# A change to a kernel

A Trainium2 kernel in Tile for eight cores. Each change is traced through the code before it is run; then its result is given, and at the end why.

## The reference

~~~python
import numpy as np
import jax
import jax.numpy as jnp
def _softmax(x, axis=-1):
    return jax.nn.softmax(x, axis=axis)
def _gelu(x):
    return jax.nn.gelu(x, approximate=True)
def _silu(x):
    return jax.nn.silu(x)
def _sigmoid(x):
    return jax.nn.sigmoid(x)
def _layernorm(x, axis=-1, eps=1e-05):
    m = jnp.mean(x, axis=axis, keepdims=True)
    v = jnp.var(x, axis=axis, keepdims=True)
    return (x - m) / jnp.sqrt(v + eps)
def _scatter_add(tgt, idx, src, axis=0):
    return tgt.at[idx].add(src)
def _segment_sum(src, seg, n):
    return jax.ops.segment_sum(src, seg, n)
kernel_name = 'mk_xattn_ffn_d1_seqx_r2_02179f'
def setup_float32(seed: int=0):
    np.random.seed(seed)
    _w = jnp.asarray
    def _rec_inputs():
        import jax
        import jax.numpy as jnp
        _rk = jax.random.key(0)
        x = -0.0003929 + 0.9999 * jax.random.normal(jax.random.fold_in(_rk, 1), (32, 512, 512), jnp.float32)
        _lenS = 512 - jax.random.randint(jax.random.fold_in(_rk, 7), (32,), 0, max(1, 512 // 4) + 1, jnp.int32)
        _lenS2 = 512 - jax.random.randint(jax.random.fold_in(_rk, 8), (32,), 0, max(1, 512 // 4) + 1, jnp.int32)
        _ctx_1024P = jax.random.normal(jax.random.fold_in(_rk, 11), (32, 16, 512), jnp.float32)
        _ctx_1024c = jax.random.dirichlet(jax.random.fold_in(_rk, 511), 0.3 * jnp.ones((16,), jnp.float32), (32, 512))
        _ctx_1024t = jnp.einsum('bsk,bkd->bsd', _ctx_1024c, _ctx_1024P)
        _ctx_1024t = _ctx_1024t * jax.lax.rsqrt(jnp.mean(jnp.square(_ctx_1024t)) + 1e-12) * 0.953939
        ctx_1024 = 2.81802e-05 + 1.00001 * (_ctx_1024t + 0.3 * jax.random.normal(jax.random.fold_in(_rk, 611), (32, 512, 512), jnp.float32))
        return (x, ctx_1024)
    x, ctx_1024 = _rec_inputs()
    def _L0_xattn_setup():
        import jax, jax.numpy as jnp
        import numpy as np
        D = 512
        key = jax.random.key(0)
        ks = jax.random.split(key, 9)
        B, Nq, Nk = (8, 1024, 1024)
        s = 1.0 / np.sqrt(D)
        return {'query': jax.random.normal(ks[0], (B, Nq, D), jnp.float32), 'key': jax.random.normal(ks[1], (B, Nk, D), jnp.float32), 'value': jax.random.normal(ks[2], (B, Nk, D), jnp.float32), 'Wq': jax.random.uniform(ks[3], (D, D), jnp.float32, -s, s), 'bq': jax.random.uniform(ks[4], (D,), jnp.float32, -s, s), 'Wk': jax.random.uniform(ks[5], (D, D), jnp.float32, -s, s), 'bk': jax.random.uniform(ks[6], (D,), jnp.float32, -s, s), 'Wv': jax.random.uniform(ks[7], (D, D), jnp.float32, -s, s), 'bv': jax.random.uniform(ks[8], (D,), jnp.float32, -s, s)}
    _L0_xattn_all = _L0_xattn_setup()
    _L0_xattn_in = {k: v for k, v in _L0_xattn_all.items() if k in ('Wq', 'bq', 'Wk', 'bk', 'Wv', 'bv')}
    del _L0_xattn_all
    def _L0_ffn_setup():
        import jax, jax.numpy as jnp
        import numpy as np
        ALPHA = 1.0
        key = jax.random.key(0)
        ks = jax.random.split(key, 7)
        B, S, IN, OUT = (8, 4096, 512, 512)
        RANK, DDIM, UDIM = (4, 100, 50)
        return {'hidden_states': jax.random.normal(ks[0], (B, S, IN), dtype=jnp.float32), 'W': jax.random.normal(ks[1], (OUT, IN), dtype=jnp.float32) * 0.02, 'b': jax.random.normal(ks[2], (OUT,), dtype=jnp.float32) * 0.02, 'lora_down': jax.random.normal(ks[3], (RANK, DDIM), dtype=jnp.float32) * 0.1, 'lora_up': jax.random.normal(ks[4], (UDIM, RANK), dtype=jnp.float32) * 0.1, 'down_aux': jax.random.normal(ks[5], (DDIM, IN), dtype=jnp.float32) * 0.03, 'up_aux': jax.random.normal(ks[6], (OUT, UDIM), dtype=jnp.float32) * 0.03}
    _L0_ffn_all = _L0_ffn_setup()
    _L0_ffn_in = {k: v for k, v in _L0_ffn_all.items() if k in ('W', 'b', 'lora_down', 'lora_up', 'down_aux', 'up_aux')}
    del _L0_ffn_all
    return {'x': x, 'ctx_1024': ctx_1024, 'L0_xattn_Wq': _L0_xattn_in['Wq'], 'L0_xattn_bq': _L0_xattn_in['bq'], 'L0_xattn_Wk': _L0_xattn_in['Wk'], 'L0_xattn_bk': _L0_xattn_in['bk'], 'L0_xattn_Wv': _L0_xattn_in['Wv'], 'L0_xattn_bv': _L0_xattn_in['bv'], 'L0_ffn_W': _L0_ffn_in['W'], 'L0_ffn_b': _L0_ffn_in['b'], 'L0_ffn_lora_down': _L0_ffn_in['lora_down'], 'L0_ffn_lora_up': _L0_ffn_in['lora_up'], 'L0_ffn_down_aux': _L0_ffn_in['down_aux'], 'L0_ffn_up_aux': _L0_ffn_in['up_aux']}
def reference_float32(x, ctx_1024, L0_xattn_Wq, L0_xattn_bq, L0_xattn_Wk, L0_xattn_bk, L0_xattn_Wv, L0_xattn_bv, L0_ffn_W, L0_ffn_b, L0_ffn_lora_down, L0_ffn_lora_up, L0_ffn_down_aux, L0_ffn_up_aux):
    import jax
    import jax.numpy as jnp
    def _L0_xattn_ref(query, key, value, Wq, bq, Wk, bk, Wv, bv):
        import jax, jax.numpy as jnp
        import numpy as np
        D = 512
        q = jnp.einsum('bnd,ed->bne', query, Wq) + bq
        k = jnp.einsum('bnd,ed->bne', key, Wk) + bk
        v = jnp.einsum('bnd,ed->bne', value, Wv) + bv
        scores = jnp.einsum('bqd,bkd->bqk', q, k)
        attn = jax.nn.softmax(scores, axis=-1)
        return jnp.einsum('bqk,bkd->bqd', attn, v)
    def _L0_ffn_ref(hidden_states, W, b, lora_down, lora_up, down_aux, up_aux):
        import jax, jax.numpy as jnp
        import numpy as np
        ALPHA = 1.0
        lilora_weight = up_aux @ (lora_up @ (lora_down @ down_aux))
        base = jnp.einsum('bsi,oi->bso', hidden_states, W) + b
        delta = jnp.einsum('bsi,oi->bso', hidden_states, lilora_weight)
        return base + ALPHA * delta
    x = x + _L0_xattn_ref(_layernorm(x, axis=-1), ctx_1024, ctx_1024, L0_xattn_Wq, L0_xattn_bq, L0_xattn_Wk, L0_xattn_bk, L0_xattn_Wv, L0_xattn_bv)
    x = x + _L0_ffn_ref(_layernorm(x, axis=-1), L0_ffn_W, L0_ffn_b, L0_ffn_lora_down, L0_ffn_lora_up, L0_ffn_down_aux, L0_ffn_up_aux)
    return x
_drawn_inputs = setup_float32
def setup_float32(seed=0):
    import zlib
    import numpy as np
    out = dict(_drawn_inputs(seed))
    spreads = {}
    factors = {'L0_xattn_bk': 8.0,
     'L0_xattn_bv': 2.705,
     'L0_ffn_b': 3.658,
     'L0_ffn_lora_up': 2.779,
     'L0_ffn_up_aux': 2.762}
    for name, (base, spread) in spreads.items():
        noise = np.random.default_rng([zlib.crc32(name.encode()), seed]).standard_normal(out[name].shape)
        drawn = base * np.exp(spread * noise) if base else spread * noise
        out[name] = jnp.asarray(drawn.astype(out[name].dtype))
    for name, factor in factors.items():
        out[name] = (out[name] * factor).astype(out[name].dtype)
    return out
def setup_inputs():
    return {k: jnp.asarray(v).astype(jnp.bfloat16) for k, v in setup_float32(0).items()}
def reference(**inputs):
    out = reference_float32(**{k: v.astype(jnp.float32) for k, v in inputs.items()})
    return jax.tree.map(lambda v: v.astype(jnp.bfloat16), out)
~~~

## The kernel

This version passes the check below.

~~~python
from concourse import mybir
from concourse.bass import MemoryType
from concourse.libnrt import PhysicalAddress, logical_to_physical_core_id
from concourse.masks import make_identity
from concourse.replica_groups import get_dma_mask_from_physical
P = 128
D = 512
T = 4
NB = 4
EPS = 1e-5
BF = mybir.dt.bfloat16
F32 = mybir.dt.float32
ALU = mybir.AluOpType
ACTF = mybir.ActivationFunctionType
AX = mybir.AxisListType.X
GROUP = [list(range(8))]
def input_shard_spec():
    sh = (("core_a", "core_b", "hbm"), None, None)
    return {"x": sh, "ctx_1024": sh}
def kernel(tc, ins, outs):
    nc = tc.nc
    x, ctx = ins["x"], ins["ctx_1024"]
    V, S, PE, G = nc.vector, nc.scalar, nc.tensor, nc.gpsimd
    outv = outs[0].rearrange("(r b) (t p) d -> b t p r d", b=NB, p=P)
    def tiled(ap):
        return ap.rearrange("(t p) d -> p t d", p=P)
    with (
        tc.sbuf_pool(name="const", bufs=1) as cst,
        tc.tile_pool(name="dr", bufs=1, space=MemoryType.DRAM) as dr,
        tc.sbuf_pool(name="work", bufs=2) as wk,
        tc.sbuf_pool(name="small", bufs=4) as sm,
        tc.psum_pool(name="mm", bufs=6) as pmm,
        tc.psum_pool(name="tp", bufs=2) as ptp,
    ):
        recv_d = dr.tile([2, 7, P, T * D], BF, name="recv_d")
        recv = cst.tile([P, 7, 2, T * D], BF, name="recv")
        xs = [cst.tile([P, T, D], BF, name=f"x{b}") for b in range(NB)]
        xb = [cst.tile([P, T, D], BF, name=f"xb{b}") for b in range(NB)]
        cs = [wk.tile([P, T, D], BF, name="cs") for b in range(NB)]
        wq = cst.tile([P, T, D], BF, name="wq")
        wkk = cst.tile([P, T, D], BF, name="wkk")
        wvT = cst.tile([P, T, D], BF, name="wvT")
        wvn = cst.tile([P, T, D], BF, name="wvn")
        wfn = cst.tile([P, T, D], BF, name="wfn")
        m_sb = cst.tile([P, T, D], BF, name="m_sb")
        wfT = cst.tile([P, T, D], BF, name="wfT")
        ident = cst.tile([P, P], BF, name="ident")
        bv_bc = cst.tile([P, D], BF, name="bv_bc")
        b_bc = cst.tile([P, D], BF, name="b_bc")
        bq_c = cst.tile([P, T], BF, name="bq_c")
        c_col = cst.tile([P, T], F32, name="c_col")
        ldT = cst.tile([100, 4], BF, name="ldT")
        lup = cst.tile([50, 4], BF, name="lup")
        dax = cst.tile([100, D], BF, name="dax")
        uax = cst.tile([P, T, 50], BF, name="uax")
        uaxT = cst.tile([50, D], BF, name="uaxT")
        t1 = cst.tile([4, D], BF, name="t1")
        t2 = cst.tile([4, D], BF, name="t2")
        eps_c = cst.tile([P, 1], F32, name="eps_c")
        junk = cst.tile([P, D], BF, name="junk")
        S.preload_act_table_set("natural_log_exp_and_others")
        wqv, wkv = tiled(ins["L0_xattn_Wq"]), tiled(ins["L0_xattn_Wk"])
        V.memset(junk[:], 0.0)
        for h in (0, 2):
            nc.sync.dma_start(wq[:, h:h + 2, :], wqv[:, h:h + 2, :])
            nc.sync.dma_start(wkk[:, h:h + 2, :], wkv[:, h:h + 2, :])
        nc.sync.dma_start(cs[0][:], tiled(ctx[0]))
        nc.sync.dma_start(wvn[:], tiled(ins["L0_xattn_Wv"]))
        nc.sync.dma_start(xs[0][:], tiled(x[0]))
        with nc.allow_non_contiguous_dma(reason="small"):
            nc.sync.dma_start(bq_c[:], ins["L0_xattn_bq"].rearrange("(t p) -> p t", p=P))
            nc.sync.dma_start(ldT[:], ins["L0_ffn_lora_down"].rearrange("r d -> d r"))
        nc.sync.dma_start(dax[:], ins["L0_ffn_down_aux"][:])
        nc.sync.dma_start(lup[:], ins["L0_ffn_lora_up"][:])
        nc.sync.dma_start(uax[:], tiled(ins["L0_ffn_up_aux"]))
        nc.sync.dma_start(wfn[:], tiled(ins["L0_ffn_W"]))
        nc.sync.dma_start(cs[1][:], tiled(ctx[1]))
        nc.sync.dma_start(xs[1][:], tiled(x[1]))
        nc.sync.dma_start(bv_bc[:], ins["L0_xattn_bv"][:].partition_broadcast(P))
        nc.sync.dma_start(b_bc[:], ins["L0_ffn_b"][:].partition_broadcast(P))
        for b in range(2, NB):
            nc.sync.dma_start(cs[b][:], tiled(ctx[b]))
            nc.sync.dma_start(xs[b][:], tiled(x[b]))
        V.memset(eps_c[:], EPS)
        make_identity(nc, ident[:])
        for b in range(NB):
            for t in range(T):
                G.tensor_add(xb[b][:, t, :], xs[b][:, t, :], bv_bc[:])
        def land(b, s):
            return recv_d[b, s] if b < 2 else recv[:, s, b - 2, :]
        def center_rows(dst, src):
            st = sm.tile([P, 6], F32, name="stw")
            mv = sm.tile([P, 2], F32, name="mvw")
            V.bn_stats(st[:], src)
            V.bn_aggr(mv[:], st[:])
            V.tensor_scalar(dst, src, mv[:, 0:1], None, ALU.subtract)
        def prep_m():
            pss = [pmm.tile([P, D], F32, name="mm") for _ in range(T)]
            for e in range(T):
                for dt in range(T):
                    PE.matmul(pss[dt][:], wq[:, e, dt * P:(dt + 1) * P], wkk[:, e, :], start=e == 0, stop=e == T - 1)
            for dt in range(T):
                if dt % 2:
                    V.tensor_copy(m_sb[:, dt, :], pss[dt][:])
                else:
                    S.copy(m_sb[:, dt, :], pss[dt][:])
            ps = pmm.tile([P, D], F32, name="mm")
            for dt in range(T):
                for e in range(T):
                    PE.matmul(ps[:, dt:dt + 1], wkk[:, e, dt * P:(dt + 1) * P], bq_c[:, e:e + 1], start=e == 0, stop=e == T - 1)
            V.tensor_copy(c_col[:], ps[:, 0:T])
        def warm():
            ps = pmm.tile([P, D], F32, name="mm")
            for _ in range(7):
                PE.matmul(ps[:], junk[:, 0:P], junk[:], start=True, stop=True)
        def u_f0():
            tp = ptp.tile([P, 2, T, P], BF, name="tp")
            for t in range(T):
                PE.transpose(tp[0:50, 0, t, :], uax[:, t, :], ident[:])
            S.copy(uaxT[:].rearrange("p (t n) -> p t n", t=T), tp[0:50, 0, :, :])
            ps = pmm.tile([P, D], F32, name="mm")
            PE.matmul(ps[0:4, :], ldT[:], dax[:], start=True, stop=True)
            S.copy(t1[:], ps[0:4, :])
        def u_f1():
            ps = pmm.tile([P, D], F32, name="mm")
            PE.matmul(ps[0:4, :], lup[:], uaxT[:], start=True, stop=True)
            S.copy(t2[:], ps[0:4, :])
        def u_fw(t):
            ps = pmm.tile([P, D], F32, name="mm")
            PE.matmul(ps[:], t2[:, t * P:(t + 1) * P], t1[:], start=True, stop=True)
            we = wk.tile([P, D], F32, name="we")
            V.tensor_add(we[:], ps[:], wfn[:, t, :])
            center_rows(wq[:, t, :], we[:])
        def transpose_pair(dst, src, t0, eng):
            tp = ptp.tile([P, 2, T, P], BF, name="tp")
            for j in range(2):
                for k in range(T):
                    PE.transpose(tp[:, j, k, :], src[:, t0 + j, k * P:(k + 1) * P], ident[:])
            o = dst[:, :, t0 * P:(t0 + 2) * P].rearrange("p k (j n) -> p j k n", j=2)
            if eng is V:
                V.tensor_copy(o, tp[:])
            else:
                S.copy(o, tp[:])
        def transpose_tile(dst, src, t):
            tp = ptp.tile([P, T, P], BF, name="tp")
            for k in range(T):
                PE.transpose(tp[:, k, :], src[:, t, k * P:(k + 1) * P], ident[:])
            S.copy(dst[:, :, t * P:(t + 1) * P], tp[:])
        def stats1(b):
            mv = sm.tile([P, T, 2], F32, name="mva")
            for t in range(T):
                st = sm.tile([P, 6], F32, name="sta")
                V.bn_stats(st[:], xs[b][:, t, :])
                V.bn_aggr(mv[:, t, :], st[:])
            rstd = sm.tile([P, T], F32, name="rstda")
            S.activation(rstd[:], mv[:, :, 1], ACTF.Ln, bias=eps_c[:])
            S.activation(rstd[:], rstd[:], ACTF.Exp, scale=-0.5)
            xn = wk.tile([P, T, D], BF, name="xn", bufs=1)
            for t in range(T):
                V.tensor_scalar(xn[:, t, :], xs[b][:, t, :], mv[:, t, 0:1], rstd[:, t:t + 1], ALU.subtract, ALU.mult)
            return xn
        st_b = [dict() for _ in range(NB)]
        def u_ln(b):
            st_b[b]["xn"] = stats1(b)
        def u_ct(b, t0):
            if t0 == 0:
                st_b[b]["cT"] = wk.tile([P, T, D], BF, name="cT")
            transpose_pair(st_b[b]["cT"], cs[b], t0, S if t0 else V)
        def u_xt(b, t0):
            if t0 == 0:
                st_b[b]["xT"] = wk.tile([P, T, D], BF, name="xT")
            transpose_pair(st_b[b]["xT"], st_b[b]["xn"], t0, S if t0 else V)
        def u_v(b, t):
            if t == 0:
                st_b[b]["v"] = wk.tile([P, T, D], BF, name="v")
            ps = mm4(st_b[b]["cT"], t, wvT)
            S.copy(st_b[b]["v"][:, t, :], ps[:])
        def u_q(b, e):
            if e == 0:
                st_b[b]["qT"] = wk.tile([P, T, D], BF, name="qT")
            ps = mm4(m_sb, e, st_b[b]["xT"])
            V.tensor_scalar(st_b[b]["qT"][:, e, :], ps[:], c_col[:, e:e + 1], None, ALU.add)
        def mm4(lhs, t, rhs):
            ps = pmm.tile([P, D], F32, name="mm")
            for k in range(T):
                PE.matmul(ps[:], lhs[:, k, t * P:(t + 1) * P], rhs[:, k, :], start=k == 0, stop=k == T - 1)
            return ps
        def u_s(b, t):
            d = st_b[b]
            if t == 0:
                for n in ("p", "pT", "x1", "x1T"):
                    d[n] = wk.tile([P, T, D], BF, name=n)
            ps = mm4(d["qT"], t, d["cT"])
            nm = sm.tile([P, 1], F32, name="nm")
            V.reduce_max(nm[:], ps[:], AX, negate=True)
            rs = sm.tile([P, 1], F32, name="rs")
            ri = d["ri", t] = sm.tile([P, 1], F32, name="ri")
            S.activation(d["p"][:, t, :], ps[:], ACTF.Exp, bias=nm[:], accum_out=rs[:])
            V.reciprocal(ri[:], rs[:])
        def u_pt(b, t):
            transpose_tile(st_b[b]["pT"], st_b[b]["p"], t)
        def u_av(b, t):
            d = st_b[b]
            ps = mm4(d["pT"], t, d["v"])
            x1 = d["x1"]
            sx = sm.tile([P, 1], F32, name="sx")
            V.scalar_tensor_tensor(x1[:, t, :], ps[:], d["ri", t][:], xb[b][:, t, :], ALU.mult, ALU.add, accum_out=sx[:])
            nmean = sm.tile([P, 1], F32, name="nmean")
            V.tensor_scalar(nmean[:], sx[:], -1.0 / D, None, ALU.mult)
            ss = sm.tile([P, 1], F32, name="ss")
            d["nmean", t], d["ss", t] = nmean, ss
        def u_x1t(b, t):
            d = st_b[b]
            transpose_tile(d["x1T"], d["x1"], t)
            ss = d["ss", t]
            S.activation(junk[:], d["x1"][:, t, :], ACTF.Square, bias=d["nmean", t][:], accum_out=ss[:])
            r2 = d["r2", t] = sm.tile([P, 1], F32, name="r2")
            S.activation(r2[:], ss[:], ACTF.Ln, bias=eps_c[:], scale=1.0 / D)
            S.activation(r2[:], r2[:], ACTF.Exp, scale=-0.5)
            x1b = d["x1b", t] = wk.tile([P, D], BF, name="x1b")
            V.tensor_add(x1b[:], d["x1"][:, t, :], b_bc[:])
        def u_ffn(b, t):
            d = st_b[b]
            ps = mm4(d["x1T"], t, wfT)
            V.scalar_tensor_tensor(xb[b][:, t, :], ps[:], d["r2", t][:], d["x1b", t][:], ALU.mult, ALU.add)
        def go(f, j):
            if 0 <= j < NB * T:
                f(j // T, j % T)
        def slot(i, fill_a, fill_b):
            go(u_pt, i)
            go(u_x1t, i - 1)
            go(u_s, i + 1)
            for f in fill_a:
                f()
            go(u_av, i)
            go(u_ffn, i - 1)
            for f in fill_b:
                f()
        def front(b):
            if b >= NB:
                return [([], [])] * T
            return [
                ([lambda: u_ln(b), lambda: u_ct(b, 0)], [lambda: u_ct(b, 2), lambda: u_v(b, 0)]),
                ([lambda: u_v(b, 1), lambda: u_xt(b, 0)], [lambda: u_v(b, 2), lambda: u_xt(b, 2)]),
                ([lambda: u_v(b, 3), lambda: u_q(b, 0)], [lambda: u_q(b, 1)]),
                ([lambda: u_q(b, 2)], [lambda: u_q(b, 3)]),
            ]
        warm()
        prep_m()
        u_ct(0, 0)
        u_ct(0, 2)
        transpose_pair(wvT, wvn, 0, V)
        transpose_pair(wvT, wvn, 2, S)
        u_ln(0)
        u_v(0, 0)
        u_v(0, 1)
        u_xt(0, 0)
        u_f0()
        u_v(0, 2)
        u_xt(0, 2)
        u_f1()
        u_v(0, 3)
        for t in range(T):
            u_q(0, t)
            u_fw(t)
        u_s(0, 0)
        fr = front(1)
        for f in fr[0][0] + fr[0][1]:
            f()
        transpose_pair(wfT, wq, 0, V)
        transpose_pair(wfT, wq, 2, S)
        for b in range(NB):
            nf = front(b + 2)
            for t in range(T):
                slot(b * T + t, *(fr[t + 1] if t < T - 1 else nf[0]))
            fr = nf
        slot(NB * T, [], [])
        pieces = [(b, t) for b in range(NB) for t in range(T)]
        with tc.collective(replica_groups=GROUP, shared_outs=[recv[:], recv_d[:]], sems=len(pieces)) as cc:
            for arm in tc.SwitchCoreId([mybir.EngineType.Pool, mybir.EngineType.SP], n=128):
                lg = arm.logical
                r = lg % 8
                root = logical_to_physical_core_id(lg - r, arm.node_id_4)
                if r:
                    dst = PhysicalAddress.from_phys(root, node_id=arm.node_id_4)
                    mask = get_dma_mask_from_physical(int(arm) % 128, root)
                    mask = sum(1 << i for i in [i for i in range(16) if mask >> i & 1][:8])
                    for i, (b, t) in enumerate(pieces):
                        cc.remote_dma(
                            land(b, r - 1)[:, t * D:(t + 1) * D], xb[b][:, t, :],
                            remote_sem=cc.sems[i], pid=dst.pnc, routing_id=dst.rid, dma_engine_mask=mask,
                        )
                else:
                    cc.wait_entry_barrier(synchronizes=[recv[:], recv_d[:]])
                    for i, (b, t) in enumerate(pieces):
                        nc.sync.dma_start(outv[b, t, :, 0, :], xb[b][:, t, :])
                        cols = slice(t * D, (t + 1) * D)
                        got = recv_d[b][:, :, cols] if b < 2 else recv[:, :, b - 2, cols]
                        cc.wait_inc(cc.sems[i], 7 * 8, acquire=[got])
                        src = got.rearrange("s p d -> p s d") if b < 2 else got
                        nc.sync.dma_start(outv[b, t, :, 1:8, :], src)
~~~

## The check

Each version is built for the chip and then run in the instruction-level simulator with its race detector on. The run must end, and the outputs must be finite and agree with the reference within bounds. A version can fail by a data race, a semaphore race, a deadlock, NaN or inf, wrong values, a read of memory that it has not written, or a refusal by the build. The simulator fills memory that was never written with NaN and refuses most reads of bytes that still belong to an earlier tile. Tile gives a tile its slot at its first write; tiles of one tag take their slots in the order in which the code first writes them, while other ready work may be reordered; a deadlock over slots is found when the kernel is built. The race detector takes semaphore waits and drains, with what follows from them, as order. Queue order serves between TensorE's matmuls and transposes, except in the row-tile case below; on another engine it does not order a compute instruction's write after an earlier compute instruction's read, whatever the distance. It also counts as data races, when nothing orders them, two engines on one PSUM bank and 32-partition quadrant, reads included; two matmuls from different row tiles of one tiling mode into one bank and quadrant; and two Pool instructions in which different Q7 cores both read or both write the same 16 partitions, the cores being counted from each operand's start partition. A wait on an engine's compute instruction covers its earlier compute instructions. Most reads of SBUF or PSUM bytes last written under another tensor's name are refused, padding included.

## Change 1, to the kernel above

~~~diff
--- before.py
+++ after.py
@@ -6,6 +6,8 @@
 P = 128
 D = 512
 T = 4
+R = 8
+C = D // R
 NB = 4
 EPS = 1e-5
 BF = mybir.dt.bfloat16
@@ -15,8 +17,14 @@
 AX = mybir.AxisListType.X
 GROUP = [list(range(8))]
 def input_shard_spec():
-    sh = (("core_a", "core_b", "hbm"), None, None)
-    return {"x": sh, "ctx_1024": sh}
+    every = ("core_a", "core_b", "hbm")
+    return {
+        "x": (every, None, None),
+        "ctx_1024": (every, None, None),
+        "L0_xattn_Wk": (None, every),
+        "L0_ffn_W": (every, None),
+        "L0_ffn_up_aux": (every, None),
+    }
 def kernel(tc, ins, outs):
     nc = tc.nc
     x, ctx = ins["x"], ins["ctx_1024"]
@@ -38,12 +46,16 @@
         xb = [cst.tile([P, T, D], BF, name=f"xb{b}") for b in range(NB)]
         cs = [wk.tile([P, T, D], BF, name="cs") for b in range(NB)]
         wq = cst.tile([P, T, D], BF, name="wq")
-        wkk = cst.tile([P, T, D], BF, name="wkk")
+        wks = cst.tile([P, T, C], BF, name="wks")
         wvT = cst.tile([P, T, D], BF, name="wvT")
         wvn = cst.tile([P, T, D], BF, name="wvn")
-        wfn = cst.tile([P, T, D], BF, name="wfn")
         m_sb = cst.tile([P, T, D], BF, name="m_sb")
-        wfT = cst.tile([P, T, D], BF, name="wfT")
+        wfs = cst.tile([C, D], BF, name="wfs")
+        wcs = cst.tile([C, D], BF, name="wcs")
+        m_own = cst.tile([P, T * C + 2], BF, name="m_own")
+        m_all = cst.tile([P, R, T * C + 2], BF, name="m_all")
+        wf_own = cst.tile([P, T * C], BF, name="wf_own")
+        wf_all = cst.tile([P, R, T * C], BF, name="wf_all")
         ident = cst.tile([P, P], BF, name="ident")
         bv_bc = cst.tile([P, D], BF, name="bv_bc")
         b_bc = cst.tile([P, D], BF, name="b_bc")
@@ -52,28 +64,27 @@
         ldT = cst.tile([100, 4], BF, name="ldT")
         lup = cst.tile([50, 4], BF, name="lup")
         dax = cst.tile([100, D], BF, name="dax")
-        uax = cst.tile([P, T, 50], BF, name="uax")
-        uaxT = cst.tile([50, D], BF, name="uaxT")
+        uas = cst.tile([C, 50], BF, name="uas")
+        uasT = cst.tile([50, C], BF, name="uasT")
         t1 = cst.tile([4, D], BF, name="t1")
-        t2 = cst.tile([4, D], BF, name="t2")
+        t2 = cst.tile([4, C], BF, name="t2")
         eps_c = cst.tile([P, 1], F32, name="eps_c")
         junk = cst.tile([P, D], BF, name="junk")
         S.preload_act_table_set("natural_log_exp_and_others")
-        wqv, wkv = tiled(ins["L0_xattn_Wq"]), tiled(ins["L0_xattn_Wk"])
         V.memset(junk[:], 0.0)
-        for h in (0, 2):
-            nc.sync.dma_start(wq[:, h:h + 2, :], wqv[:, h:h + 2, :])
-            nc.sync.dma_start(wkk[:, h:h + 2, :], wkv[:, h:h + 2, :])
+        nc.sync.dma_start(wq[:], tiled(ins["L0_xattn_Wq"]))
+        with nc.allow_non_contiguous_dma(reason="small"):
+            nc.scalar.dma_start(wks[:], tiled(ins["L0_xattn_Wk"]))
+            nc.scalar.dma_start(bq_c[:], ins["L0_xattn_bq"].rearrange("(t p) -> p t", p=P))
         nc.sync.dma_start(cs[0][:], tiled(ctx[0]))
         nc.sync.dma_start(wvn[:], tiled(ins["L0_xattn_Wv"]))
         nc.sync.dma_start(xs[0][:], tiled(x[0]))
         with nc.allow_non_contiguous_dma(reason="small"):
-            nc.sync.dma_start(bq_c[:], ins["L0_xattn_bq"].rearrange("(t p) -> p t", p=P))
             nc.sync.dma_start(ldT[:], ins["L0_ffn_lora_down"].rearrange("r d -> d r"))
         nc.sync.dma_start(dax[:], ins["L0_ffn_down_aux"][:])
         nc.sync.dma_start(lup[:], ins["L0_ffn_lora_up"][:])
-        nc.sync.dma_start(uax[:], tiled(ins["L0_ffn_up_aux"]))
-        nc.sync.dma_start(wfn[:], tiled(ins["L0_ffn_W"]))
+        nc.sync.dma_start(uas[:], ins["L0_ffn_up_aux"][:])
+        nc.sync.dma_start(wfs[:], ins["L0_ffn_W"][:])
         nc.sync.dma_start(cs[1][:], tiled(ctx[1]))
         nc.sync.dma_start(xs[1][:], tiled(x[1]))
         nc.sync.dma_start(bv_bc[:], ins["L0_xattn_bv"][:].partition_broadcast(P))
@@ -83,54 +94,62 @@
             nc.sync.dma_start(xs[b][:], tiled(x[b]))
         V.memset(eps_c[:], EPS)
         make_identity(nc, ident[:])
-        for b in range(NB):
-            for t in range(T):
-                G.tensor_add(xb[b][:, t, :], xs[b][:, t, :], bv_bc[:])
         def land(b, s):
             return recv_d[b, s] if b < 2 else recv[:, s, b - 2, :]
-        def center_rows(dst, src):
-            st = sm.tile([P, 6], F32, name="stw")
-            mv = sm.tile([P, 2], F32, name="mvw")
-            V.bn_stats(st[:], src)
-            V.bn_aggr(mv[:], st[:])
-            V.tensor_scalar(dst, src, mv[:, 0:1], None, ALU.subtract)
         def prep_m():
-            pss = [pmm.tile([P, D], F32, name="mm") for _ in range(T)]
-            for e in range(T):
-                for dt in range(T):
-                    PE.matmul(pss[dt][:], wq[:, e, dt * P:(dt + 1) * P], wkk[:, e, :], start=e == 0, stop=e == T - 1)
-            for dt in range(T):
-                if dt % 2:
-                    V.tensor_copy(m_sb[:, dt, :], pss[dt][:])
-                else:
-                    S.copy(m_sb[:, dt, :], pss[dt][:])
             ps = pmm.tile([P, D], F32, name="mm")
             for dt in range(T):
                 for e in range(T):
-                    PE.matmul(ps[:, dt:dt + 1], wkk[:, e, dt * P:(dt + 1) * P], bq_c[:, e:e + 1], start=e == 0, stop=e == T - 1)
-            V.tensor_copy(c_col[:], ps[:, 0:T])
+                    PE.matmul(ps[:, dt * C:(dt + 1) * C], wq[:, e, dt * P:(dt + 1) * P], wks[:, e, :], start=e == 0, stop=e == T - 1)
+            for h in range(2):
+                for e in range(T):
+                    PE.matmul(ps[h * C:(h + 1) * C, T * C:T * C + 1], wks[:, e, :], bq_c[:, e:e + 1], start=e == 0, stop=e == T - 1)
+            S.copy(m_own[:, 0:T * C], ps[:, 0:T * C])
+            S.copy(m_own[:, T * C:].bitcast(F32), ps[:, T * C:T * C + 1])
         def warm():
             ps = pmm.tile([P, D], F32, name="mm")
             for _ in range(7):
                 PE.matmul(ps[:], junk[:, 0:P], junk[:], start=True, stop=True)
-        def u_f0():
+        def prep_f():
             tp = ptp.tile([P, 2, T, P], BF, name="tp")
-            for t in range(T):
-                PE.transpose(tp[0:50, 0, t, :], uax[:, t, :], ident[:])
-            S.copy(uaxT[:].rearrange("p (t n) -> p t n", t=T), tp[0:50, 0, :, :])
+            PE.transpose(tp[0:50, 0, 0, 0:C], uas[:], ident[0:C, 0:C])
+            S.copy(uasT[:], tp[0:50, 0, 0, 0:C])
             ps = pmm.tile([P, D], F32, name="mm")
             PE.matmul(ps[0:4, :], ldT[:], dax[:], start=True, stop=True)
-            S.copy(t1[:], ps[0:4, :])
-        def u_f1():
-            ps = pmm.tile([P, D], F32, name="mm")
-            PE.matmul(ps[0:4, :], lup[:], uaxT[:], start=True, stop=True)
-            S.copy(t2[:], ps[0:4, :])
-        def u_fw(t):
-            ps = pmm.tile([P, D], F32, name="mm")
-            PE.matmul(ps[:], t2[:, t * P:(t + 1) * P], t1[:], start=True, stop=True)
-            we = wk.tile([P, D], F32, name="we")
-            V.tensor_add(we[:], ps[:], wfn[:, t, :])
-            center_rows(wq[:, t, :], we[:])
+            V.tensor_copy(t1[:], ps[0:4, :])
+            ps = pmm.tile([P, D], F32, name="mm")
+            PE.matmul(ps[0:4, 0:C], lup[:], uasT[:], start=True, stop=True)
+            S.copy(t2[:], ps[0:4, 0:C])
+            ps = pmm.tile([P, D], F32, name="mm")
+            PE.matmul(ps[0:C, :], t2[:], t1[:], start=True, stop=True)
+            we = wk.tile([C, D], F32, name="we", bufs=1)
+            V.tensor_add(we[:], ps[0:C, :], wfs[:])
+            st = sm.tile([C, 6], F32, name="stw")
+            mv = sm.tile([C, 2], F32, name="mvw")
+            V.bn_stats(st[:], we[:])
+            V.bn_aggr(mv[:], st[:])
+            V.tensor_scalar(wcs[:], we[:], mv[:, 0:1], None, ALU.subtract)
+            tp = ptp.tile([P, 2, T, P], BF, name="tp")
+            for k in range(T):
+                PE.transpose(tp[:, 0, k, 0:C], wcs[:, k * P:(k + 1) * P], ident[0:C, 0:C])
+            S.copy(wf_own[:].rearrange("p (k c) -> p k c", k=T), tp[:, 0, :, 0:C])
+        def gather():
+            with tc.collective(replica_groups=GROUP, shared_outs=[m_all[:], wf_all[:]], sems=2) as cc:
+                for sem, every, own in zip(cc.sems, (m_all, wf_all), (m_own, wf_own)):
+                    cc.remote_dma_broadcast_einops(every[:], own[:], remote_sem=sem, repeat="R p f -> S p R f")
+                for sem, every in zip(cc.sems, (m_all, wf_all)):
+                    cc.wait_inc(sem, 16, acquire=[every[:]])
+            for h in range(2):
+                half = slice(h * C, (h + 1) * C)
+                V.tensor_copy(c_col[half, :], m_all[half, h::2, T * C:].bitcast(F32)[:, :, 0])
+            for e in range(T):
+                V.tensor_copy(
+                    m_sb[:, e, :].rearrange("p (k r c) -> p k r c", k=T, r=2),
+                    m_all[:, 2 * e:2 * e + 2, 0:T * C].rearrange("p r (k c) -> p k r c", k=T),
+                )
+            for b in range(NB):
+                for t in range(T):
+                    G.tensor_add(xb[b][:, t, :], xs[b][:, t, :], bv_bc[:])
         def transpose_pair(dst, src, t0, eng):
             tp = ptp.tile([P, 2, T, P], BF, name="tp")
             for j in range(2):
@@ -178,7 +197,9 @@
         def u_q(b, e):
             if e == 0:
                 st_b[b]["qT"] = wk.tile([P, T, D], BF, name="qT")
-            ps = mm4(m_sb, e, st_b[b]["xT"])
+            ps = pmm.tile([P, D], F32, name="mm")
+            for k in range(T):
+                PE.matmul(ps[:], m_sb[:, e, k * P:(k + 1) * P], st_b[b]["xT"][:, k, :], start=k == 0, stop=k == T - 1)
             V.tensor_scalar(st_b[b]["qT"][:, e, :], ps[:], c_col[:, e:e + 1], None, ALU.add)
         def mm4(lhs, t, rhs):
             ps = pmm.tile([P, D], F32, name="mm")
@@ -221,7 +242,9 @@
             V.tensor_add(x1b[:], d["x1"][:, t, :], b_bc[:])
         def u_ffn(b, t):
             d = st_b[b]
-            ps = mm4(d["x1T"], t, wfT)
+            ps = pmm.tile([P, D], F32, name="mm")
+            for k in range(T):
+                PE.matmul(ps[:], d["x1T"][:, k, t * P:(t + 1) * P], wf_all[:, :, k * C:(k + 1) * C], start=k == 0, stop=k == T - 1)
             V.scalar_tensor_tensor(xb[b][:, t, :], ps[:], d["r2", t][:], d["x1b", t][:], ALU.mult, ALU.add)
         def go(f, j):
             if 0 <= j < NB * T:
@@ -254,21 +277,18 @@
         u_ln(0)
         u_v(0, 0)
         u_v(0, 1)
+        prep_f()
+        gather()
         u_xt(0, 0)
-        u_f0()
         u_v(0, 2)
         u_xt(0, 2)
-        u_f1()
         u_v(0, 3)
         for t in range(T):
             u_q(0, t)
-            u_fw(t)
         u_s(0, 0)
         fr = front(1)
         for f in fr[0][0] + fr[0][1]:
             f()
-        transpose_pair(wfT, wq, 0, V)
-        transpose_pair(wfT, wq, 2, S)
         for b in range(NB):
             nf = front(b + 2)
             for t in range(T):
~~~

### Trace

1. Hunks, in the diff's order.
 - Constants: `R = 8`, `C = 64`.
 - Shard spec: Wk split on axis 1, ffn W and up_aux on axis 0.
 - Tiles: `wkk`, `wfn`, `wfT`, `uax`, `uaxT` go; `wks`, `wfs`, `wcs`, `m_own`, `m_all`, `wf_own`, `wf_all`, `uas`, `uasT` come; `t2` shrinks to [4, 64].
 - Loads: `wks` and `bq_c` move to the scalar queue; `wq` becomes one DMA.
 - The Pool adds into `xb` move into `gather`; `center_rows` goes.
 - `prep_m` uses one PSUM bank (tag `mm`); `prep_f` replaces `u_f0`, `u_f1`, `u_fw`; `gather` adds a collective with two semaphores.
 - `u_q` and `u_ffn` change operand indexing; the call sequence changes.

2. Shard shapes. Wk [512, 512] on axis 1 gives [512, 64]; `tiled` gives [128, 4, 64], equal to `wks`. W gives [64, 512] for `wfs`, and up_aux gives [64, 50] for `uas`. Scores need Wq^T·Wk, whose columns are Wk's columns, so the axis-1 shard yields 64 of its columns. All shapes agree.

3. `prep_m`, main part. For `dt` = 0, `e` = 0..3 writes `ps[:, 0:64]`; `dt` = 1 writes columns 64..127; `dt` = 3 writes 192..255. Does the `start` of `dt` = 1 spoil `dt` = 0? The Trainium skill's PSUM page says `first_mm` clears the bits of the bank and not the data. The group of `dt` = 0 has already had its `e` = 3 matmul, so its sums stay. The groups run one after another, never interleaved.

4. `prep_m`, bias part. `h` = 0 writes `ps[0:64, 256:257]` and `h` = 1 writes `ps[64:128, 256:257]`; K is 128, M is 64. Different row tiles in one bank? Both use all 128 rows, so only the column tile differs, at start partitions 0 and 64, both multiples of 32 and in disjoint quadrants. All 128 partitions of column 256 are written before `S.copy(... ps[:, T * C:T * C + 1])`. Only ScalarE reads this bank.

5. `m_own`. Its row is 258 bf16 = 516 bytes. Columns 0..255 come from the first copy and 256..257 from the fp32 view at byte 512, a multiple of 4. Every byte is written before the broadcast reads it. A `m_all` rank row starts at 516·r, also a multiple of 4, so the fp32 view at 516·r + 512 is aligned. Could the low half of an fp32 c value look like a bf16 NaN? Some may, but the broadcast carries m_own's bytes and the only arithmetic reads are `m_all[:, ..., 0:T * C]` and the fp32 view. Whether the simulator inspects DMA payloads for NaN is not in the printed lines.

6. Unpacking. `m_all[p, r, k*64+c]` holds M[128k+p, 64r+c]. For `e` = 0, ranks 0 and 1 go to `m_sb[p, 0, k*128 + 64r + c]`; for `e` = 3, ranks 6 and 7. Hence `m_sb[p, e, 128k+j]` = M[128k+p, 128e+j]. `u_q` reads `m_sb[:, e, k * P:(k + 1) * P]`, which is exactly the block that the old `mm4(m_sb, e, ...)` took. Both copy views are [128, 4, 2, 64].

7. `c_col`. For `h` = 1 the source takes ranks 1, 3, 5, 7 on partitions 64..127, where partition 64+j holds c[64r+j]. So `c_col[64+j, e]` = c[128e+64+j]; `h` = 0 gives the lower half with ranks 0, 2, 4, 6. The result is the old c vector. Each side is [64, 4].

8. `prep_f`. `uas` transposed with the 64×64 identity gives [50, 64]; an even run of 64 bf16 makes whole words. `lup` [50, 4] with `uasT` gives [4, 64], `t2`; `t2` with `t1` gives [64, 512]. `we` adds `wfs`; the row mean over IN is subtracted as before. The four transposes put Wf[64r+c, 128k+p] at `wf_own[p, 64k+c]`. Row tiles: these K = 64 transposes all start at partition 0. Is the `tp` bank read before being written? `tp[:, 0, :, 0:C]` covers exactly what the transposes wrote; the rest is not read. PSUM tags `mm` (6) and `tp` (2) hold only short-lived tiles here.

9. `u_ffn`. `wf_all[:, :, k * C:(k + 1) * C]` is [128, 8, 64], streaming output 64r+c in order, 512 columns into one bank. `ps[:]` is 2-D while the moving operand is 3-D; the element counts agree, and whether the builder compares more than counts is not printed.

10. Collective. Each core broadcasts `m_own` into slot R of every core's `m_all`, then `wf_own`. Does rank order match shard order? The final code places logical r at output rows `r`, and `GROUP` is the same list, so the shard index is the logical index. Are the destinations free? `m_all` and `wf_all` sit in the bufs=1 pool with their own tags, and no earlier instruction touches them. The Pool and Vector copies follow `wait_inc(sem, 16, acquire=[every[:]])`.

11. Is 16 the right count? In the last collective, 8 engines per sender and 7 senders give `7 * 8`, one increment per engine. If 16 engines serve eight destinations, two per destination, eight senders give 16. This fits, but the body of the broadcast call is left out and the split is not guessed further. Each tensor has its own semaphore, so one tensor's arrivals cannot meet the other's wait.

12. `wait_entry_barrier` is absent in `gather`. In the final block only the root, which sends nothing, calls it; the senders do not. Here every core sends, so that pattern is consistent. How the ready handshake is emitted is not printed.

13. Moved Pool adds. `xb[b]` is first read by `u_av` (and later sent); the call to `gather()` precedes every `slot`, so the writer comes first. The 16 adds all start at partition 0, so Q7 cores stay on their own partitions. The adds wait on DMAs of `xs`, which need no slot. `cs[2]` waits for `u_ct(0, ...)`, traced before `gather`; `cs[3]` waits for `u_ct(1, ...)`, whose work needs nothing from a `cs[3]` load. No cycle appears.

14. Leftovers. No use of `wkk`, `wfT`, `wfn`, `uax` remains. `wq` is no longer overwritten. Space falls: about 13.7 KB of const tiles leave and about 12 KB arrive, while `we` loses a buffer.

15. Weighing. No fault follows from the printed lines. The riskiest new access is the read of `m_all` after a remote broadcast, closed by `cc.wait_inc(sem, 16, acquire=[every[:]])` if the count is as computed. The residual doubts are that count, the fp32 bits carried in a bf16 tile, and the 3-D moving operand. The forecast is a pass.

Verdict before the run: it passes the check (chance of passing: 72 in 100).

### Result

The version produced NaN or inf.

~~~text
concourse.bass_interp.WorkerFailure: Worker process crashed during simulation: 3 (exit code 1)
Worker 3 raised bass_rust.NonfiniteError: m_own_132 has 2 nan elements, 0.006056201550387597%
~~~

## Trying a fix

Step 5 raised this doubt. In `m_own`, 2 of 128 × 258 = 33,024 elements is the message's 0.006056 percent: halves of fp32 c values, in columns 256 and 257, read as bf16 NaN. The repair can send finite bf16 numbers; a rounded value and its remainder keep the row width.

~~~diff
--- before.py
+++ after.py
@@ -105,6 +105,6 @@
                 for e in range(T):
                     PE.matmul(ps[h * C:(h + 1) * C, T * C:T * C + 1], wks[:, e, :], bq_c[:, e:e + 1], start=e == 0, stop=e == T - 1)
-            S.copy(m_own[:, 0:T * C], ps[:, 0:T * C])
-            S.copy(m_own[:, T * C:].bitcast(F32), ps[:, T * C:T * C + 1])
+            S.copy(m_own[:, 0:T * C + 1], ps[:, 0:T * C + 1])
+            V.scalar_tensor_tensor(m_own[:, T * C + 1:T * C + 2], m_own[:, T * C:T * C + 1], -1.0, ps[:, T * C:T * C + 1], ALU.mult, ALU.add)
         def warm():
             ps = pmm.tile([P, D], F32, name="mm")
@@ -142,5 +142,5 @@
             for h in range(2):
                 half = slice(h * C, (h + 1) * C)
-                V.tensor_copy(c_col[half, :], m_all[half, h::2, T * C:].bitcast(F32)[:, :, 0])
+                V.tensor_add(c_col[half, :], m_all[half, h::2, T * C], m_all[half, h::2, T * C + 1])
             for e in range(T):
                 V.tensor_copy(
~~~

Column 256 holds c rounded to bf16 and column 257 the rounded remainder, both finite; their fp32 sum restores c to about 16 bits before `qT` is rounded to bf16. Shapes, slots and semaphore counts are unchanged. VectorE now reads the PSUM bank after ScalarE, ordered by the dependency on column 256. Both inputs of each add start in one quadrant. The main risk is a second fault in the broadcast or its 3-D operands, which the NaN may have hidden. Chance of passing: 77 in 100.

The patched version passed the check.

The run confirms that `m_own` no longer trips the check; the patched version was not run on a chip. The patch cures the fault: both columns hold bf16 numbers. It gives up the exact fp32 c. The cause's "in columns 256 and 257" is too wide: with c finite, only the low half, in one of the two, can be NaN. Neither hunk was tested alone; the second decodes the pair that the first writes, so they belong together. A separate F32 tile for c with its own broadcast might have kept c exact, but it was not tried.

## Why change 1 failed

The rule that decides is that, in most reads by an instruction or a DMA, the elements must be finite in the dtype of the view through which they are read; the read that met it is likely the broadcast's source read, `own[:]`, which takes no bitcast and so is bf16. Before the change, c went straight from PSUM into the F32 tile `c_col`.

On a chip only the checker objects: the Trainium skill's DMA page makes a plain transfer a memory copy, and `c_col` reads the word back as the same F32.

The trace in hindsight. Step 5 asked the right question: "Could the low half of an fp32 c value look like a bf16 NaN? Some may". It then set it aside because only the fp32 view does arithmetic on those columns, and left payload inspection open as "not in the printed lines". The check lists "NaN or inf" as a failure without limiting it to arithmetic.

The odds were computable. Of 65536 low halves, 254 are bf16 NaN and 2 are infinite, 1 in 256. With 64 distinct values on each of eight cores, 512 in all, about two hits were to be expected if those bits are spread evenly. Step 15 listed the doubt and still forecast a pass.

Step 14's space sum is right for the five tiles that go, 13712 bytes, and for the 12040 that arrive; the shrinkage of `t2`, which it did not count, frees 896 more. Step 11's count of 16 was correct: each of eight senders adds 2. Step 10 was wrong to put the Pool work in `gather` behind `wait_inc`: that call only declares a count, and later accesses to `m_all` and `wf_all` wait for it, while the Pool adds touch neither. This did no harm. The patched version keeps the row width, the counts and the 3-D moving operand, and it passed, so those residual doubts of step 15 were unfounded under this check.

To carry over. When a change packs fp32 words into a bf16 tile through `bitcast`, check whether anything reads that tile at its declared dtype, a transfer included, and count how many low halves can be NaN or inf patterns.
